# A change to a kernel

A Trainium2 kernel in raw Bass. Each change is traced through the code before it is run; then its result is given, and at the end why.

## The inputs

From the reference program:

~~~python
kernel_name = 'mk_perceiver_d1_seqx_r2_7116a6'
~~~

The reference program's inputs, by name, type and shape:

~~~text
x: float32 [1, 512, 512]
ctx_1024: float32 [1, 8192, 512]
L0_xattn_gamma_x: float32 [512]
L0_xattn_beta_x: float32 [512]
L0_xattn_gamma_l: float32 [512]
L0_xattn_beta_l: float32 [512]
L0_xattn_Wq: float32 [512, 512]
L0_xattn_Wkv: float32 [512, 1024]
L0_xattn_Wo: float32 [512, 512]
L0_attn_Wq: float32 [8, 512, 512]
L0_attn_bq: float32 [8, 512]
L0_attn_Wk: float32 [8, 512, 512]
L0_attn_bk: float32 [8, 512]
L0_attn_Wv: float32 [8, 512, 512]
L0_attn_bv: float32 [8, 512]
L0_attn_Wo: float32 [8, 512, 512]
L0_attn_bo: float32 [8, 512]
L0_attn_ln1_s: float32 [8, 512]
L0_attn_ln1_b: float32 [8, 512]
L0_attn_Wf1: float32 [8, 512, 2048]
L0_attn_bf1: float32 [8, 2048]
L0_attn_Wf2: float32 [8, 2048, 512]
L0_attn_bf2: float32 [8, 512]
L0_attn_ln2_s: float32 [8, 512]
L0_attn_ln2_b: float32 [8, 512]
L0_ffn_controller: float32 [512, 16, 4]
L0_ffn_f1: float32 [512, 16, 4, 64]
L0_ffn_f2: float32 [16, 4, 64, 512]
L0_ffn_bias: float32 [16, 4, 64]
~~~

## The kernel

This version passes the check below. Parts that the changes do not touch are left out, as marked.

~~~python
from contextlib import ExitStack
import numpy as np
import concourse.bass as bass
from concourse import mybir
F32 = mybir.dt.float32
F16 = mybir.dt.float16
BF16 = mybir.dt.bfloat16
ALU = mybir.AluOpType
ACT = mybir.ActivationFunctionType
AX_X = mybir.AxisListType.X
P = 128
TOK = 512
D = 512
TT = TOK // P
CH = D // P
HD = 64
PAIRS = D // (2 * HD)
CTX = 8192
BLK = 512
# ... lines 20 to 26 left out
F2, KQVO, F1 = 0, 4, 8
# ... lines 28 to 34 left out
def slots(w, first, count, dtype, width):
    flat = w[:, first:first + count].rearrange("p a c n -> p (a c n)")
    if dtype != w.dtype:
        flat = flat.bitcast(dtype)
# ... lines 39 to 46 left out
def latents_phase(k):
    nc = k.nc
    sems = []
    with ExitStack() as ctx:
        def sb(name, shape, dt):
            return ctx.enter_context(nc.sbuf_tensor(name, shape, dt))
        def sem(name):
            sems.append(nc.alloc_semaphore(name))
            return sems[-1]
# ... lines 56 to 74 left out
        tp = [ctx.enter_context(nc.psum_tensor(f"tp{i}", [P, TOK], F32)) for i in range(2)]
        mm = [ctx.enter_context(nc.psum_tensor(f"mm{i}", [P, 512], F32)) for i in range(4)]
# ... lines 77 to 87 left out
        with nc.Block() as block:
# ... lines 89 to 181 left out
            def _(act):
# ... lines 183 to 189 left out
                for p in range(PAIRS):
                    act.wait_ge(mm_ready, p + 1)
                    for s in range(2):
                        for half in range(2):
                            a.activation(k.q_hi[HD * half:HD * (half + 1), 2 * p + s, :],
                                         mm[p % 4][HD * s:HD * (s + 1), :], ACT.Copy,
                                         scale=HD ** -0.5).then_inc(hi_copied, 1)
# ... lines 197 to 250 left out
def context_phase(k):
    nc = k.nc
    with ExitStack() as ctx:
        def sb(name, shape, dt):
            return ctx.enter_context(nc.sbuf_tensor(name, shape, dt))
        def sem(name):
            return ctx.enter_context(nc.semaphore(name))
        def pb(name, shape, dt):
            return ctx.enter_context(nc.psum_tensor(name, shape, dt))
# ... lines 260 to 275 left out
        tp = [pb(f"c_tp{n}", [P, BLK], F32) for n in range(2)]
# ... lines 277 to 284 left out
        tp_ready, xt_hi_done, xt_lo_done = (sem(n) for n in ("c_tp_ready", "xt_hi_done", "xt_lo_done"))
# ... lines 286 to 308 left out
        with nc.Block() as block:
# ... lines 310 to 363 left out
            def _(dve):
# ... lines 365 to 384 left out
                def low(i, u, c):
                    b = 2 * i + u
                    dve.wait_ge(xt_hi_done, CH * b + c + 1)
                    v.tensor_tensor(xt_lo[u][:, c, :], tp[c % 2][:], xt_hi[u][:, c, :],
                                    ALU.subtract).then_inc(xt_lo_done, 1)
# ... lines 390 to 460 left out
            def _(act):
                a = nc.scalar
                def high(i, u, c):
                    b = 2 * i + u
                    act.wait_ge(tp_ready, CH * b + c + 1)
                    if not is_first(i) and c == 0:
                        act.wait_ge(v_ready, SUB * (b - 1))
                    a.activation(xt_hi[u][:, c, :], tp[c % 2][:], ACT.Copy).then_inc(xt_hi_done, 1)
# ... lines 469 to 504 left out
            def _(pe):
                t_ = nc.tensor
                def transposes(i, u, c):
                    b = 2 * i + u
                    pe.wait_ge(norm_done, SUB * b + SUB)
                    if not (is_first(i) and u == 0 and c < 2):
                        pe.wait_ge(xt_lo_done, CH * b + c - 1)
                    for t in range(SUB):
                        m = t_.transpose(tp[c % 2][:, t * P:(t + 1) * P], xn[:, t, c * P:(c + 1) * P], k.ident[:])
                    m.then_inc(tp_ready, 1)
                def project(i, u, t, out, off, back, free, ready):
                    b = 2 * i + u
                    n = SUB * b + t
                    pe.wait_ge(xt_lo_done, CH * b + CH)
                    if not (is_first(i) and u == 0 and t < back):
                        pe.wait_ge(free, n - back + 1)
                    rows = slice(t * P, (t + 1) * P)
                    for c in range(CH):
                        m = product3(t_, out[:], (xt_hi[u][:, c, rows], xt_lo[u][:, c, rows]),
                                     (k.wg_hi[:, c, off:off + D], k.wg_lo[:, c, off:off + D]),
                                     c == 0, c == CH - 1)
                    m.then_inc(ready, 1)
# ... lines 527 to 583 left out
def attention_phase(k):
# ... lines 585 to 588 left out
    with ExitStack() as ctx:
        def sb(name, shape, dt):
            return ctx.enter_context(nc.sbuf_tensor(name, shape, dt))
        def sem(name):
            return ctx.enter_context(nc.semaphore(name))
        def pb(name, shape, dt):
            return ctx.enter_context(nc.psum_tensor(name, shape, dt))
# ... lines 596 to 615 left out
        scores_ready, exp_done, pv_done = (sem(n) for n in ("scores_ready", "exp_done", "pv_done"))
# ... lines 617 to 625 left out
        with nc.Block() as block:
# ... lines 627 to 720 left out
            def _(dve):
# ... lines 722 to 726 left out
                def pair_max(p):
# ... lines 728 to 733 left out
                    v.tensor_scalar(rneg[:], rmax[:], -1.0 / M_UNIT, None, ALU.mult).then_inc(rneg_done, 1)
                def out_scale(p):
                    dve.wait_ge(out_copied, 2 * (p + 1))
                    v.reciprocal(o_inv, o_sum[p % 2]).then_inc(out_inv, 1)
                    dve.wait_ge(out_inv, p + 1)
                    v.tensor_tensor(o_t, o_raw[p % 2], o_inv, ALU.mult).then_inc(out_scaled, 1)
                def out_low(p):
                    dve.wait_ge(oh_done, p + 1)
                    v.tensor_tensor(k.o_lo[:, p, :], o_t, k.o_hi[:, p, :], ALU.subtract).then_inc(ol_done, 1)
# ... lines 743 to 747 left out
                for p in range(PAIRS):
# ... lines 749 to 753 left out
                    with dve.Fori(0, KB) as b:
                        for j in range(SUB):
# ... lines 756 to 758 left out
                            dve.wait_ge(exp_done, 2 + step + 1)
                            dve.wait_ge(dve_summed, P_BUFS + step)
                            v.tensor_tensor(sums[:, mine], sums[:, mine], probs[j][:, mine], ALU.add)\
# ... lines 762 to 772 left out
            def _(act):
                a = nc.scalar
                act.sem_inc(exp_done, 2)
                def row_maxima(p):
                    act.wait_ge(rows_ready, p + 1)
                    for s in range(2):
                        a.activation(k.q_lo[HD:HD + 1, 2 * p + s, :], side[HD * s:HD * s + 1, :],
                                     ACT.Copy).then_inc(rows_done, 1)
                def out_high(p):
                    act.wait_ge(out_scaled, p + 1)
                    a.activation(k.o_hi[:, p, :], o_t, ACT.Copy).then_inc(oh_done, 1)
                row_maxima(0)
                for p in range(PAIRS):
                    def exponentials(b):
                        for j in range(SUB):
# ... lines 788 to 792 left out
                            a.activation(probs[j][:], sc[j % 2][:], ACT.Exp).then_inc(exp_done, 1)
                    with act.Fori(0, KB - PIECES if p else KB) as b:
                        exponentials(b)
                    if p:
                        act.wait_ge(w_staged, 16 * STAGES * p)
                        with act.Fori(KB - PIECES, KB) as b:
                            exponentials(b)
                            n = b - (KB - PIECES)
                            a.activation(hi_pieces[:, bass.ds(4 * XWO + PIECES * (p - 1) + n, 1), :],
                                         staged_pieces[:, bass.ds(n, 1), :], ACT.Copy).then_inc(w_hi, 1)
# ... lines 803 to 807 left out
                    a.activation(o_sum[p % 2], side[:], ACT.Copy).then_inc(out_copied, 1)
                    a.activation(o_raw[p % 2], pv[:], ACT.Copy).then_inc(out_copied, 1)
# ... lines 810 to 813 left out
            def _(pe):
# ... lines 815 to 826 left out
                def scores(p, i, u, j):
# ... lines 828 to 830 left out
                    pe.wait_ge(exp_done, step + 1)
# ... lines 832 to 836 left out
                def weigh(p, i, u, j, last):
# ... lines 838 to 840 left out
                    pe.wait_ge(exp_done, 2 + step + 1)
                    for s in range(2):
                        rows = slice(s * HD, (s + 1) * HD)
                        m = t_.matmul(pv[rows, :], vb[slot][:, j, rows], probs[j][:, s * TOK:(s + 1) * TOK],
                                      start=False, stop=last)
# ... lines 846 to 856 left out
                def row_sums(p):
# ... lines 858 to 860 left out
                    for s in range(2):
                        m = t_.matmul(side[s * HD:(s + 1) * HD, :], k.ones[:, 0:HD],
                                      sums[:, s * TOK:(s + 1) * TOK], start=True, stop=True)
                    m.then_inc(sums_ready, 1)
                def block_steps(p, i, u, last):
                    for j in range(0, SUB, 2):
                        for n in range(2):
                            if j + 2 < SUB:
                                scores(p, i, u, j + 2 + n)
                            elif not last:
# ... lines 871 to 873 left out
                        for n in range(2):
                            weigh(p, i, u, j + n, last and j + n == SUB - 1)
# ... lines 876 to 896 left out
FF = 2048
FT = FF // P
EPS_LAYER = 1e-6
EPS_Z = 1e-6
# ... lines 901 to 910 stand in the diff
    with ExitStack() as ctx:
        def sb(name, shape, dt):
            return ctx.enter_context(nc.sbuf_tensor(name, shape, dt))
        def sem(name):
            return ctx.enter_context(nc.semaphore(name))
        def pb(name, shape, dt):
            return ctx.enter_context(nc.psum_tensor(name, shape, dt))
# ... lines 918 to 921 left out
        h_hi = sb("h_hi", [P, FT, TOK], F16)
        h_lo = k.h_lo
        hf = [sb(f"hf{n}", [P, 4, HALF], F32) for n in range(2)]
        key_t = h_hi[:, 0:8, :].rearrange("p a n -> p (a n)").bitcast(F32).rearrange("p (a n) -> p a n", a=CH)
# ... lines 926 to 938 stand in the diff
        cols = sb("cols", [P, LAYERS, COLS], F32)
        cur = sb("cur", [P, COLS], F32)
        stats = sb("l_stats", [P, TT, 6], F32)
# ... lines 942 to 960 stand in the diff
            "l_vec_in", "l_zeroed", "cols_ready", "cols_done", "cur_done"))
        bc_attn_in, bc_ff_in = sem("bc_attn_in"), sem("bc_ff_in")
# ... lines 963 to 970 stand in the diff
            "l_stats_done", "l_mv_done", "l_var_done", "l_rstd_done", "l_scaled", "normed"))
        tp_ready, xt_hi_done, xt_lo_done = (sem(n) for n in ("l_tp_ready", "l_xt_hi_done", "l_xt_lo_done"))
        f1_ready, f1_gelu, h_hi_done, h_lo_done = (sem(n) for n in ("f1_ready", "f1_gelu", "h_hi_done", "h_lo_done"))
        final_added, projected, stream_added = sem("final_added"), sem("projected"), sem("stream_added")
# ... lines 975 to 984 left out
        def source(l, c):
            if c < KQVO:
                w = k.wf2[l, c * D:(c + 1) * D, :]
            elif is_last(l):
                w = k.ef1[:, (c - KQVO) * D:(c - KQVO + 1) * D]
            elif c < F1:
                w = (k.wk, k.wq_l, k.wv, k.wo)[c - KQVO][l + 1]
            else:
                w = k.wf1[l + 1, :, (c - F1) * D:(c - F1 + 1) * D]
            return w.rearrange("(c p) n -> p c n", p=P)
        nc.clear_and_free_semaphores(k.spare_semaphores)
        with nc.Block() as block:
            @block.sync
            def _(sp):
# ... lines 999 to 1002 left out
                def broadcast(dst, vecs, l, done):
                    for n, b in enumerate(vecs):
                        sp.dma_start(dst[:, n, :], b[l].unsqueeze(0).to_broadcast([P, D])).then_inc(done, 16)
# ... lines 1006 to 1028 left out
            def _(pool):
                g = nc.gpsimd
                g.memset(vec_rows[96:128, 0, :], 0.0).then_inc(zeroed, 1)
                pool.wait_ge(zeroed, 1)
                def inverse_std(n, t):
                    pool.wait_ge(var_done, n + 1)
                    g.tensor_tensor(rstd[:, t:t + 1], var_eps[:, t:t + 1], k.neg_half[:, 0:1],
                                    ALU.pow).then_inc(rstd_done, 1)
# ... lines 1037 to 1059 stand in the diff
            @block.vector
            def _(dve):
                v = nc.vector
                def weight_low(done, slot, st, n):
                    dve.wait_ge(w_hi, done)
                    v.tensor_tensor(wt_lo[:, slot, n, :], stage[st][:, n, :], wt_hi[:, slot, n, :],
                                    ALU.subtract).then_inc(w_lo_dve, 1)
                def low(m, t):
                    dve.wait_ge(xt_hi_done, m + 1)
                    v.tensor_tensor(xt_lo[:, :, t * P:(t + 1) * P], tp[t % 2][:], xt_hi[:, :, t * P:(t + 1) * P],
                                    ALU.subtract).then_inc(xt_lo_done, 1)
                def tile_stats(m, t, src, eps):
# ... lines 1072 to 1076 left out
                    v.tensor_scalar(var_eps[:, t:t + 1], mv[:, t, 1:2], eps, None, ALU.add).then_inc(var_done, 1)
                def tile_bias(l, t, bank, bc):
                    dve.wait_ge(tok_ready, 2 * TT * l + t + 1)
                    v.tensor_tensor(pre[t % 2][:], bank, bc[:, 0, :], ALU.add).then_inc(tok_biased, 1)
                def tile_residual(l, t):
                    n, m, r = 2 * TT * l + t, TT + 2 * TT * l + t, t % TT
                    dve.wait_ge(tok_gelu, n + 1)
                    v.tensor_tensor(res[:, r, :], res[:, r, :], pre[t % 2][:], ALU.add).then_inc(tok_added, 1)
                    dve.wait_ge(tok_added, n + 1)
                    tile_stats(m, r, res[:, r, :], EPS_LAYER)
                def tile_norm(l, t, bc):
                    n, m, r = 2 * TT * l + t, TT + 2 * TT * l + t, t % TT
                    v.scalar_tensor_tensor(out=res[:, r, :], in0=res[:, r, :], scalar=mv[:, r, 0:1],
                                           in1=bc[:, 1, :], op0=ALU.subtract, op1=ALU.mult).then_inc(scaled, 1)
                    dve.wait_ge(scaled, n + 1)
                    dve.wait_ge(rstd_done, m + 1)
                    v.scalar_tensor_tensor(out=res[:, r, :], in0=res[:, r, :], scalar=rstd[:, r:r + 1],
                                           in1=bc[:, 2, :], op0=ALU.mult, op1=ALU.add).then_inc(normed, 1)
                def stream_stats(t):
                    dve.wait_ge(projected, t + 1)
                    v.tensor_tensor(k.x_sb[:, t, :], k.x_sb[:, t, :], mm[t][:], ALU.add).then_inc(stream_added, 1)
                    dve.wait_ge(stream_added, t + 1)
                    tile_stats(t, t, k.x_sb[:, t, :], EPS_OUTER)
                def stream_norm(t):
                    dve.wait_ge(rstd_done, t + 1)
                    v.tensor_scalar(res[:, t, :], k.x_sb[:, t, :], mv[:, t, 0:1], rstd[:, t:t + 1],
                                    ALU.subtract, ALU.mult).then_inc(normed, 1)
# ... lines 1104 to 1111 left out
                kq = tp[0][:, 0, 0:64].rearrange("p (a l c) -> p l a c", a=2, l=LAYERS)
                bv = tp[0][:, 0, 64:96].rearrange("p (l c) -> p l c", l=LAYERS)
                two = cols[:, :, NEG:NEG + 8].rearrange("p l (a c) -> p l a c", a=2)
                plus = cols[:, :, PLUS:PLUS + 8].rearrange("p l (a c) -> p l a c", a=2)
                v.tensor_scalar(two, kq, -1.0, None, ALU.mult).then_inc(cols_done, 1)
                v.tensor_scalar(plus, kq, 1.0, None, ALU.add).then_inc(cols_done, 1)
                v.tensor_copy(cols[:, :, BV:BV + 4], bv).then_inc(cols_done, 1)
                v.tensor_copy(cols[:, :, BF1:BF1 + FT],
                              tp[1][:, 0, :].rearrange("p (l c) -> p l c", l=LAYERS)).then_inc(cols_done, 1)
                stream_norm(3)
                for t in range(TT - 1):
                    low(t, t)
                dve.sem_inc(w_lo_dve, 32)
                dve.wait_ge(cols_done, 4)
                dve.sem_inc(tok_biased, 2)
                v.tensor_copy(cur[:], cols[:, 0, :]).then_inc(cur_done, 1)
                def body(l):
# ... lines 1129 to 1203 stand in the diff
                    tile_residual(l, 2)
                    tile_residual(l, 3)
                    tile_norm(l, 2, bc_attn)
                    tile_norm(l, 3, bc_attn)
                    low(m0 + 2, 2)
                    low(m0 + 3, 3)
                    for quarter in range(8):
                        half, q = quarter // 4, quarter % 4
                        dve.wait_ge(h_hi_done, 8 * l + quarter + 1)
                        v.tensor_tensor(h_lo[:, 4 * q:4 * q + 4, half * HALF:(half + 1) * HALF], hf[quarter % 2][:],
                                        h_hi[:, 4 * q:4 * q + 4, half * HALF:(half + 1) * HALF],
                                        ALU.subtract).then_inc(h_lo_done, 1)
                        for n in range(2):
                            piece = 2 * quarter + n
                            weight_low(32 + 48 * l + 16 + piece + 1, KQVO + piece // 4, stage_of(KQVO + piece // 4), piece % 4)
                    dve.wait_ge(bc_ff_in, 48 * l + 48)
# ... lines 1220 to 1225 stand in the diff
                        if t == 1 and not last:
                            dve.wait_ge(f1_gelu, 4 + 32 * l + 32)
# ... lines 1228 to 1235 stand in the diff
                                .then_inc(final_added, 1)
                over_layers(dve, body)
            @block.scalar
            def _(act):
                a = nc.scalar
                def weight_high(slot, st, n):
                    a.activation(wt_hi[:, slot, n, :], stage[st][:, n, :], ACT.Copy).then_inc(w_hi, 1)
                def high(m, t):
                    act.wait_ge(tp_ready, m + 1)
                    a.activation(xt_hi[:, :, t * P:(t + 1) * P], tp[t % 2][:], ACT.Copy).then_inc(xt_hi_done, 1)
                def tile_gelu(l, t):
                    act.wait_ge(tok_biased, 2 + 2 * TT * l + t + 1)
                    a.activation(pre[t % 2][:], pre[t % 2][:], ACT.Gelu_apprx_tanh).then_inc(tok_gelu, 1)
                for t in range(TT - 1):
                    high(t, t)
                act.sem_inc(w_hi, 32)
                act.sem_inc(f1_gelu, 4)
                def body(l):
                    last = is_last(l)
                    m0 = TT + 2 * TT * l
                    def chunk_piece(c, n):
# ... lines 1257 to 1282 stand in the diff
                    high(m0 + 1, 1)
                    tile_gelu(l, 2)
                    tile_gelu(l, 3)
                    def hidden(j):
# ... lines 1287 to 1290 left out
                        a.activation(hf[quarter % 2][:, f % 4, :], mm[j % 4][:, 0:HALF], ACT.Gelu_apprx_tanh,
                                     bias=cur[:, BF1 + f:BF1 + f + 1]).then_inc(f1_gelu, 1)
                        if j % 4 == 3:
                            half, q = quarter // 4, quarter % 4
                            act.wait_ge(f1_gelu, 4 + 32 * l + j + 1)
                            a.activation(h_hi[:, 4 * q:4 * q + 4, half * HALF:(half + 1) * HALF], hf[quarter % 2][:],
                                         ACT.Copy).then_inc(h_hi_done, 1)
                            for n in range(2):
                                piece = 2 * quarter + n
                                if piece == 0:
# ... lines 1301 to 1317 stand in the diff
                t_ = nc.tensor
                def transposes(m, t):
                    pe.wait_ge(normed, m + 1)
                    if not (isinstance(m, int) and m < 2):
                        pe.wait_ge(xt_lo_done, m - 1)
                    for c in range(CH):
                        x = t_.transpose(tp[t % 2][:, c, :], res[:, t, c * P:(c + 1) * P], k.ident[:])
                    x.then_inc(tp_ready, 1)
                for t in range(TT):
                    rows = slice(t * P, (t + 1) * P)
                    for c in range(PAIRS):
                        x = product3(t_, mm[t][:], (k.o_hi[:, c, rows], k.o_lo[:, c, rows]),
# ... lines 1330 to 1333 left out
                t_.transpose(tp[0][:, 0, :], vec_rows[:, 0, :], k.ident[:])
                t_.transpose(tp[1][:, 0, :], vec_rows[:, 1, :], k.ident[:]).then_inc(cols_ready, 1)
                pe.wait_ge(cols_done, 4)
                for t in range(TT - 1):
                    transposes(t, t)
                def body(l):
                    last = is_last(l)
# ... lines 1341 to 1400 stand in the diff
                        pe.wait_ge(f1_gelu, 32 * l + j + 1)
                        project(mm[j % 4], F1 + f // 4, f % 4, 2 * half, 2, f1_ready)
                    pe.wait_ge(w_lo_pool, 16 * l + 16)
                    for t in range(TT):
                        rows = slice(t * P, (t + 1) * P)
# ... lines 1406 to 1417 stand in the diff
GROUPS = TOK // NE
TILE_GROUPS = P // NE
EP = EX // 2
QUADS = EX * GROUPS // P
C_GROUP, C_HALF, C_TIE, C_COLS = 0, 8, 72, 88
def expert_phase(k):
    nc = k.nc
    with ExitStack() as ctx:
        def sb(name, shape, dt):
            return ctx.enter_context(nc.sbuf_tensor(name, shape, dt))
        def sem(name):
            return ctx.enter_context(nc.semaphore(name))
        def pb(name, shape, dt):
            return ctx.enter_context(nc.psum_tensor(name, shape, dt))
# ... lines 1432 to 1478 left out
        def slot(m):
            return F2 + m if m < 4 else KQVO + m - 4
        with nc.Block() as block:
# ... lines 1482 to 1501 left out
            def _(pool):
# ... lines 1503 to 1510 left out
                for m in range(4):
                    pool.wait_ge(staged[m % 2], 16 * (m // 2 + 1))
                    for n in range(4):
                        pool.wait_ge(w_hi, 4 * m + n + 1)
                        g.tensor_tensor(wt_lo[:, slot(m), n, :], stage[m % 2][:, n, :], wt_hi[:, slot(m), n, :],
                                        ALU.subtract).then_inc(w_lo_pool, 1)
            @block.vector
            def _(dve):
# ... lines 1519 to 1524 left out
                for t in range(TT):
                    dve.wait_ge(mv_done, t + 1)
                    v.tensor_scalar(var_eps[:, t:t + 1], mv[:, t, 1:2], EPS_OUTER, None, ALU.add).then_inc(var_done, 1)
                for t in range(TT):
                    dve.wait_ge(rstd_done, t + 1)
                    v.tensor_scalar(f[:, t, :], k.x_sb[:, t, :], mv[:, t, 0:1], rstd[:, t:t + 1],
                                    ALU.subtract, ALU.mult).then_inc(normed, 1)
                dve.wait_ge(c_in, 48)
                dve.wait_ge(ctl_hi_done, 1)
                v.tensor_tensor(ctl_lo[:], ctl[:], ctl_hi[:], ALU.subtract).then_inc(ctl_lo_done, 1)
                dve.wait_ge(bias_ready, 1)
                v.tensor_copy(bias_cols[:], work[3][:, 0:EP]).then_inc(bias_done, 1)
                for c in range(CH):
                    dve.wait_ge(ft_hi_done, c + 1)
                    v.tensor_tensor(ft_lo[:, c, :], work[c % 2][:], ft_hi[:, c, :], ALU.subtract).then_inc(ft_lo_done, 1)
                for t in range(TT):
                    dve.wait_ge(fr_hi_done, t + 1)
                    v.tensor_tensor(f_lo[:, t, :], f[:, t, :], f_hi[:, t, :], ALU.subtract).then_inc(fr_lo_done, 1)
                dve.wait_ge(logits_ready, 1)
                grouped = logits.rearrange("e (g t) -> e g t", t=NE)
                v.tensor_tensor(grouped, work[2][0:EX, :].rearrange("e (g t) -> e g t", t=NE),
                                cst[0:EX, C_TIE:C_TIE + NE].unsqueeze(1).to_broadcast([EX, GROUPS, NE]),
                                ALU.add).then_inc(logits_done, 1)
# ... lines 1548 to 1557 left out
                for t in range(TT):
                    v.tensor_tensor(spread[:, t, :, t * TILE_GROUPS:(t + 1) * TILE_GROUPS],
                                    pick[:, t, :].unsqueeze(2).to_broadcast([P, EX, TILE_GROUPS]),
                                    cst[:, C_GROUP:C_GROUP + TILE_GROUPS].unsqueeze(1).to_broadcast([P, EX, TILE_GROUPS]),
                                    ALU.mult).then_inc(spread_done, 1)
                for n in range(TT * CH):
# ... lines 1564 to 1566 left out
                    v.tensor_tensor(sel_lo[:, c, :, groups], work[n % 4][:].rearrange("p (e g) -> p e g", g=TILE_GROUPS),
                                    sel_hi[:, c, :, groups], ALU.subtract).then_inc(sel_lo_done, 1)
                for b in range(EP // 8):
                    dve.wait_ge(inner_ready, 8 * (b + 1))
                    v.tensor_tensor(inner[b % 2], work[2 + b % 2][:].rearrange("p (a n) -> p a n", a=8),
                                    bias_cols[:, 8 * b:8 * b + 8].unsqueeze(2).to_broadcast([P, 8, 2 * GROUPS]),
                                    ALU.add).then_inc(inner_biased, 1)
                    dve.wait_ge(inner_biased, b + 1)
                    v.scalar_tensor_tensor(out=inner[b % 2], in0=inner[b % 2], scalar=0.0,
                                           in1=cst[:, C_HALF:C_HALF + 2 * GROUPS].unsqueeze(1).to_broadcast([P, 8, 2 * GROUPS]),
                                           op0=ALU.max, op1=ALU.mult).then_inc(inner_relu, 1)
                    dve.wait_ge(in_hi_done, b + 1)
                    v.tensor_tensor(in_lo[:, 8 * b:8 * b + 8, :], inner[b % 2], in_hi[:, 8 * b:8 * b + 8, :],
                                    ALU.subtract).then_inc(in_lo_done, 1)
# ... lines 1581 to 1716 left out
def perceiver_kernel(nc, args, out):
# ... lines 1718 to 1741 left out
    with ExitStack() as ctx:
        def sb(name, shape, dt):
            return ctx.enter_context(nc.sbuf_tensor(name, shape, dt))
# ... lines 1745 to 1747 left out
        k.ones = sb("ones", [P, P], F32)
# ... lines 1749 to 1753 left out
        with nc.sbuf_tensor("h_lo", [P, FT, TOK], BF16) as k.h_lo, ExitStack() as xattn:
            def xsb(name, shape, dt):
                return xattn.enter_context(nc.sbuf_tensor(name, shape, dt))
# ... lines 1757 to 1803 left out
~~~

## The check

Each version is built for the chip and then run in the instruction-level simulator with its race detector on. The run must end, and the outputs must be finite and agree with the reference within bounds. A version can fail by a data race, a semaphore race, a deadlock, NaN or inf, wrong values, a read of memory that it has not written, or a refusal by the build. The simulator fills memory that was never written with NaN and refuses most reads of bytes that still belong to an earlier tile.

## Change 1, to the kernel above

~~~diff
--- before.py
+++ after.py
@@ -901,10 +901,10 @@
 HALF = TOK // 2
 NQ = FF // D
 K_, Q_, V_ = 0, 1, 2
-GROUP_ORDER = ([(K_, at, half) for half in range(2) for at in range(4)]
-               + [(w, at, half) for w in (Q_, V_) for at in range(4) for half in range(2)])
-SECOND = 4
-LAST_TILE = 2
+GROUPS_LAYER = 3 * CH
+KS_EPS_MAX = 2.0 ** 46
+KS_MIN = 1e-30
+SECOND_TILES = (8, 10)
 NEG, PLUS, BV, BF1, COLS = 0, 8, 16, 20, 36
 def layers_phase(k):
     nc = k.nc
@@ -926,13 +926,11 @@
         qry_t = h_hi[:, 8:16, :].rearrange("p a n -> p (a n)").bitcast(F32).rearrange("p (a n) -> p a n", a=CH)
         val_hi = h_lo[:, 0:4, :].bitcast(F16)
         val_lo = h_lo[:, 4:8, :]
-        den = [hf[n][:, 0:2, :].rearrange("p a n -> p (a n)") for n in range(2)]
-        inv = [hf[n][:, 2:4, :].rearrange("p a n -> p (a n)") for n in range(2)]
-        kv_prod = [h_lo[:, n:n + 1, :].rearrange("p a n -> p (a n)").bitcast(F32) for n in (12, 15)]
-        relu_t = [h_lo[:, 13 + n:14 + n, :].rearrange("p a n -> p (a n)").bitcast(F32) for n in range(2)]
-        exp_t = [sb(f"exp_t{n}", [P, HALF], F32) for n in range(2)]
+        relu_t = [h_lo[:, 8 + 2 * n:10 + 2 * n, :].rearrange("p a n -> p (a n)").bitcast(F32) for n in range(2)]
+        kv_prod = h_lo[:, 12:14, :].rearrange("p a n -> p (a n)").bitcast(F32)
         res = k.res
         pre = [sb(f"pre{n}", [P, D], F32) for n in range(2)]
+        exp_t = pre
         bc_attn = sb("bc_attn", [P, 3, D], F32)
         bc_ff = sb("bc_ff", [P, 3, D], F32)
         vec_rows = sb("vec_rows", [P, 2, P], F32)
@@ -942,19 +940,18 @@
         mv = sb("l_mv", [P, TT, 2], F32)
         var_eps = sb("l_var_eps", [P, TT], F32)
         rstd = sb("l_rstd", [P, TT], F32)
-        ks_part = sb("ks_part", [P, CH, 2], F32)
-        kv_part = sb("kv_part", [P, CH, 2], F32)
         ks = sb("ks", [P, CH], F32)
+        ks_eps = sb("ks_eps", [P, CH], F32)
+        ks_neg = sb("ks_neg", [P, CH], F32)
+        ks_neg_inv = sb("ks_neg_inv", [P, CH], F32)
         kv = sb("kv", [P, CH], F32)
+        kv_neg = sb("kv_neg", [P, CH], F32)
         mm = [pb(f"l_mm{n}", [P, D], F32) for n in range(4)]
         tok = [pb(f"l_tok{n}", [P, D], F32) for n in range(2)]
         tp = [pb(f"l_tp{n}", [P, CH, P], F32) for n in range(2)]
-        def half_of(b):
-            return b[:, 0:2, :].rearrange("p a n -> p (a n)") if b in tp else b[:, 0:HALF]
-        def bank(g):
-            return mm[g] if g < 4 else [tok[0], tok[1], tp[0]][g - 4] if g < 7 else mm[(g - 7) % 4]
-        def bank_freed(g):
-            return g - 6 if g < 11 else g - 3
+        def flat(b):
+            return b[:].rearrange("p a n -> p (a n)") if b in tp else b[:]
+        group_bank = mm + [tok[0], tok[1], tp[0], mm[0]] + [mm[1], mm[2], mm[3], mm[0]]
         attn_out = [tp[n][:].rearrange("p c n -> p (c n)") for n in range(2)] + [t[:] for t in tok]
         staged = [sem(f"staged{n}") for n in range(STAGES)]
         vec_in, zeroed, cols_ready, cols_done, cur_done = (sem(n) for n in (
@@ -963,8 +960,9 @@
         w_hi, w_lo_dve, w_lo_pool = sem("w_hi"), sem("w_lo_dve"), sem("w_lo_pool")
         proj_ready, relu_done, exp_done, exp_rounded, proj_used = (sem(n) for n in (
             "proj_ready", "relu_done", "l_exp_done", "exp_rounded", "proj_used"))
-        ks_done, den_done, inv_done, qz_done, kv_done, val_hi_done, val_lo_done = (sem(n) for n in (
-            "ks_done", "den_done", "inv_done", "qz_done", "kv_done", "val_hi_done", "val_lo_done"))
+        ks_ready, ks_negated, ks_inverted, log_done, rest_done, kv_ready, val_done, val_hi_done, val_lo_done = (
+            sem(n) for n in ("ks_ready", "ks_negated", "ks_inverted", "log_done", "rest_done", "kv_ready", "val_done",
+                             "val_hi_done", "val_lo_done"))
         tok_ready, tok_biased, tok_gelu, tok_added = (sem(n) for n in (
             "tok_ready", "tok_biased", "tok_gelu", "tok_added"))
         stats_done, mv_done, var_done, rstd_done, scaled, normed = (sem(n) for n in (
@@ -1037,23 +1035,13 @@
                 for t in range(TT):
                     inverse_std(t, t)
                 def body(l):
-                    pool.wait_ge(proj_ready, 24 * l + 1)
                     def f2_low(c):
                         for n in range(4):
                             pool.wait_ge(w_hi, 32 + 48 * l + 4 * c + n + 1)
                             g.tensor_tensor(wt_lo[:, c, n, :], stage[stage_of(c)][:, n, :], wt_hi[:, c, n, :],
                                             ALU.subtract).then_inc(w_lo_pool, 1)
-                    def weighted(at):
-                        pool.wait_ge(inv_done, 4 * l + at + 1)
-                        g.tensor_tensor(qry_t[:, at, :], qry_t[:, at, :], inv[at % 2], ALU.mult).then_inc(qz_done, 1)
-                    f2_low(0)
-                    f2_low(1)
-                    weighted(0)
-                    weighted(1)
-                    weighted(2)
-                    f2_low(2)
-                    weighted(3)
-                    f2_low(3)
+                    for c in range(4):
+                        f2_low(c)
                     for t in range(2 * TT):
                         inverse_std(TT + 2 * TT * l + t, t % TT)
                 over_layers(pool, body)
@@ -1129,75 +1117,57 @@
                     last = is_last(l)
                     m0 = TT + 2 * TT * l
                     dve.wait_ge(cur_done, l + 1)
-                    def elu1(g, dst, **kw):
-                        which, at, half = GROUP_ORDER[g]
-                        dve.wait_ge(exp_done, 16 * l + g + 1)
-                        v.tensor_scalar(exp_t[g % 2][:], exp_t[g % 2][:], -1.0, 1.0, ALU.add, ALU.add).then_inc(exp_rounded, 1)
-                        dve.wait_ge(exp_rounded, 16 * l + g + 1)
-                        v.scalar_tensor_tensor(out=dst[:, at, half * HALF:(half + 1) * HALF],
-                                               in0=half_of(bank(g)),
+                    def elu1(i, dst, **kw):
+                        which, at = i // CH, i % CH
+                        dve.wait_ge(exp_done, 2 * CH * l + i + 1)
+                        v.tensor_scalar(exp_t[i % 2][:], exp_t[i % 2][:], -1.0, 1.0, ALU.add, ALU.add).then_inc(exp_rounded, 1)
+                        dve.wait_ge(exp_rounded, 2 * CH * l + i + 1)
+                        v.scalar_tensor_tensor(out=dst[:, at, :], in0=flat(group_bank[i]),
                                                scalar=cur[:, PLUS + 4 * which + at:PLUS + 4 * which + at + 1],
-                                               in1=exp_t[g % 2][:], op0=ALU.add, op1=ALU.max, **kw).then_inc(proj_used, 1)
-                    def inverse(at):
-                        dve.wait_ge(proj_used, 24 * l + 8 + 2 * at + 2)
-                        v.tensor_scalar(den[at % 2], qry_t[:, at, :], ks[:, at:at + 1], EPS_Z,
-                                        ALU.mult, ALU.add).then_inc(den_done, 1)
-                        dve.wait_ge(den_done, 4 * l + at + 1)
-                        if at >= 2:
-                            dve.wait_ge(qz_done, 4 * l + at - 1)
-                        v.reciprocal(inv[at % 2], den[at % 2]).then_inc(inv_done, 1)
+                                               in1=exp_t[i % 2][:], op0=ALU.add, op1=ALU.max, **kw).then_inc(proj_used, 1)
+                    def key_sums():
+                        dve.wait_ge(proj_used, GROUPS_LAYER * l + CH)
+                        v.tensor_scalar(ks_eps[:], ks[:], 1.0 / EPS_Z, KS_EPS_MAX, ALU.mult, ALU.min).then_inc(ks_ready, 1)
+                        v.tensor_scalar(ks_neg[:], ks[:], KS_MIN, -1.0, ALU.max, ALU.mult).then_inc(ks_negated, 1)
+                        dve.wait_ge(ks_negated, l + 1)
+                        v.reciprocal(ks_neg_inv[:], ks_neg[:]).then_inc(ks_inverted, 1)
                     def value_sum(at):
-                        for half in range(2):
-                            g = 16 + 2 * at + half
-                            dve.wait_ge(proj_ready, 24 * l + g + 1)
-                            v.scalar_tensor_tensor(out=kv_prod[half], in0=half_of(bank(g)),
-                                                   scalar=cur[:, BV + at:BV + at + 1],
-                                                   in1=key_t[:, at, half * HALF:(half + 1) * HALF],
-                                                   op0=ALU.add, op1=ALU.mult,
-                                                   accum_out=kv_part[:, at, half:half + 1]).then_inc(proj_used, 1)
-                        dve.wait_ge(proj_used, 24 * l + 16 + 2 * at + 2)
-                        v.tensor_tensor(kv[:, at:at + 1], kv_part[:, at, 0:1], kv_part[:, at, 1:2],
-                                        ALU.add).then_inc(kv_done, 1)
+                        i = 2 * CH + at
+                        dve.wait_ge(proj_ready, GROUPS_LAYER * l + i + 1)
+                        v.scalar_tensor_tensor(out=kv_prod, in0=flat(group_bank[i]), scalar=cur[:, BV + at:BV + at + 1],
+                                               in1=key_t[:, at, :], op0=ALU.add, op1=ALU.mult,
+                                               accum_out=kv[:, at:at + 1]).then_inc(proj_used, 1)
+                        dve.wait_ge(proj_used, GROUPS_LAYER * l + i + 1)
+                        dve.wait_ge(ks_inverted, l + 1)
+                        v.tensor_tensor(kv_neg[:, at:at + 1], kv[:, at:at + 1], ks_neg_inv[:, at:at + 1],
+                                        ALU.mult).then_inc(kv_ready, 1)
+                        dve.wait_ge(kv_ready, CH * l + at + 1)
+                        dve.wait_ge(rest_done, CH * l + at + 1)
+                        v.tensor_scalar(qry_t[:, at, :], qry_t[:, at, :], -1.0, kv_neg[:, at:at + 1],
+                                        ALU.add, ALU.mult).then_inc(val_done, 1)
                     def value_low(at):
-                        dve.wait_ge(val_hi_done, 4 * l + at + 1)
-                        v.scalar_tensor_tensor(out=val_lo[:, at, :], in0=qry_t[:, at, :], scalar=kv[:, at:at + 1],
-                                               in1=val_hi[:, at, :], op0=ALU.mult, op1=ALU.subtract).then_inc(val_lo_done, 1)
-                    for g in range(8):
-                        if g == LAST_TILE:
-                            low(m0 - 1, TT - 1)
-                        which, at, half = GROUP_ORDER[g]
-                        elu1(g, key_t, accum_out=ks_part[:, at, half:half + 1])
-                    dve.wait_ge(proj_used, 24 * l + 8)
-                    v.tensor_tensor(ks[:], ks_part[:, :, 0], ks_part[:, :, 1], ALU.add).then_inc(ks_done, 1)
-                    elu1(8, qry_t)
-                    elu1(9, qry_t)
-                    dve.wait_ge(ks_done, l + 1)
-                    inverse(0)
-                    elu1(10, qry_t)
-                    elu1(11, qry_t)
-                    inverse(1)
-                    elu1(12, qry_t)
-                    elu1(13, qry_t)
-                    inverse(2)
-                    elu1(14, qry_t)
-                    elu1(15, qry_t)
-                    value_sum(0)
-                    inverse(3)
-                    value_sum(1)
-                    value_low(0)
-                    value_sum(2)
-                    value_low(1)
-                    value_sum(3)
-                    value_low(2)
-                    value_low(3)
+                        dve.wait_ge(val_hi_done, CH * l + at + 1)
+                        v.tensor_tensor(val_lo[:, at, :], qry_t[:, at, :], val_hi[:, at, :],
+                                        ALU.subtract).then_inc(val_lo_done, 1)
+                    low(m0 - 1, TT - 1)
+                    for at in range(CH):
+                        elu1(at, key_t, accum_out=ks[:, at:at + 1])
+                    key_sums()
+                    for at in range(CH):
+                        elu1(CH + at, qry_t)
+                    for at in range(CH):
+                        value_sum(at)
+                        if at:
+                            value_low(at - 1)
+                    value_low(CH - 1)
                     dve.wait_ge(bc_attn_in, 48 * l + 48)
                     tile_bias(l, 0, attn_out[0], bc_attn)
                     tile_residual(l, 0)
                     tile_bias(l, 1, attn_out[1], bc_attn)
                     tile_norm(l, 0, bc_attn)
                     tile_residual(l, 1)
+                    low(m0 + 0, 0)
                     tile_norm(l, 1, bc_attn)
-                    low(m0 + 0, 0)
                     low(m0 + 1, 1)
                     tile_bias(l, 2, attn_out[2], bc_attn)
                     tile_bias(l, 3, attn_out[3], bc_attn)
@@ -1220,6 +1190,8 @@
                     for t in range(TT):
                         for n in range(4):
                             weight_low(32 + 48 * l + 32 + 4 * t + n + 1, F1 + t, stage_of(F1 + t), n)
+                        if t and not last:
+                            low(m0 + TT + t - 1, t - 1)
                         tile_bias(l, TT + t, tok[t % 2][:], bc_ff)
                         tile_residual(l, TT + t)
                         tile_norm(l, TT + t, bc_ff)
@@ -1228,8 +1200,6 @@
                             dve.sem_inc(passed, 1)
                             v.tensor_copy(cur[:], cols[:, bass.ds(l + 1, 1), :].rearrange("p a n -> p (a n)"))\
                                 .then_inc(cur_done, 1)
-                        if t and not last:
-                            low(m0 + TT + t - 1, t - 1)
                         if last:
                             dve.wait_ge(normed, m0 + TT + t + 1)
                             v.tensor_tensor(k.x_sb[:, t, :], k.x_sb[:, t, :], res[:, t, :], ALU.add)\
@@ -1257,26 +1227,58 @@
                         if n == 0:
                             act.wait_ge(staged[stage_of(c)], 64 * l + 16 * (c // STAGES + 1))
                         weight_high(c, stage_of(c), n)
+                    def elu_parts(i):
+                        which, at = i // CH, i % CH
+                        act.wait_ge(proj_ready, GROUPS_LAYER * l + i + 1)
+                        a.activation(relu_t[i % 2], flat(group_bank[i]), ACT.Relu, scale=-1.0,
+                                     bias=cur[:, NEG + 4 * which + at:NEG + 4 * which + at + 1]).then_inc(relu_done, 1)
+                        act.wait_ge(relu_done, 2 * CH * l + i + 1)
+                        if i >= 2:
+                            act.wait_ge(proj_used, GROUPS_LAYER * l + i - 1)
+                        a.activation(exp_t[i % 2][:], relu_t[i % 2], ACT.Exp, scale=-1.0).then_inc(exp_done, 1)
+                    def rest(at):
+                        act.wait_ge(ks_ready, l + 1)
+                        act.wait_ge(proj_used, GROUPS_LAYER * l + CH + at + 1)
+                        a.activation(qry_t[:, at, :], qry_t[:, at, :], ACT.Ln, scale=ks_eps[:, at:at + 1],
+                                     bias=k.ones[:, 0:1]).then_inc(log_done, 1)
+                        act.wait_ge(log_done, CH * l + at + 1)
+                        a.activation(qry_t[:, at, :], qry_t[:, at, :], ACT.Exp, scale=-1.0).then_inc(rest_done, 1)
+                    def value_high(at):
+                        act.wait_ge(val_done, CH * l + at + 1)
+                        a.activation(val_hi[:, at, :], qry_t[:, at, :], ACT.Copy).then_inc(val_hi_done, 1)
+                    nc.scalar.preload_act_table_set("natural_log_exp_and_others")
+                    for n in range(4):
+                        chunk_piece(F2, n)
+                    high(m0 - 1, TT - 1)
                     act.wait_ge(cur_done, l + 1)
-                    for g in range(16):
-                        if g == LAST_TILE:
-                            high(m0 - 1, TT - 1)
-                        which, at, half = GROUP_ORDER[g]
-                        act.wait_ge(proj_ready, 24 * l + g + 1)
-                        a.activation(relu_t[g % 2], half_of(bank(g)), ACT.Relu, scale=-1.0,
-                                     bias=cur[:, NEG + 4 * which + at:NEG + 4 * which + at + 1]).then_inc(relu_done, 1)
-                        act.wait_ge(relu_done, 16 * l + g + 1)
-                        if g >= 2:
-                            act.wait_ge(proj_used, 24 * l + g - 1)
-                        a.activation(exp_t[g % 2][:], relu_t[g % 2], ACT.Exp, scale=-1.0).then_inc(exp_done, 1)
-                        if g >= 4:
-                            chunk_piece(F2 + (g - 4) // 4, g % 4)
-                    for at in range(CH):
-                        chunk_piece(F2 + 3, at)
-                        act.wait_ge(kv_done, 4 * l + at + 1)
-                        act.wait_ge(qz_done, 4 * l + at + 1)
-                        a.activation(val_hi[:, at, :], qry_t[:, at, :], ACT.Copy,
-                                     scale=kv[:, at:at + 1]).then_inc(val_hi_done, 1)
+                    for n in range(2):
+                        chunk_piece(F2 + 1, n)
+                    elu_parts(0)
+                    elu_parts(1)
+                    chunk_piece(F2 + 1, 2)
+                    elu_parts(2)
+                    chunk_piece(F2 + 1, 3)
+                    elu_parts(3)
+                    elu_parts(4)
+                    chunk_piece(F2 + 2, 0)
+                    elu_parts(5)
+                    rest(0)
+                    elu_parts(6)
+                    rest(1)
+                    elu_parts(7)
+                    rest(2)
+                    rest(3)
+                    nc.scalar.preload_act_table(ACT.Gelu_apprx_tanh)
+                    for n in range(1, 4):
+                        chunk_piece(F2 + 2, n)
+                    value_high(0)
+                    chunk_piece(F2 + 3, 0)
+                    chunk_piece(F2 + 3, 1)
+                    value_high(1)
+                    chunk_piece(F2 + 3, 2)
+                    chunk_piece(F2 + 3, 3)
+                    value_high(2)
+                    value_high(3)
                     tile_gelu(l, 0)
                     tile_gelu(l, 1)
                     high(m0 + 0, 0)
@@ -1301,17 +1303,17 @@
                                     act.wait_ge(tok_ready, 2 * TT * l + TT)
                                 chunk_piece(KQVO + piece // 4, piece % 4)
                     for j in range(32):
-                        if j == 6:
+                        if j == SECOND_TILES[0]:
                             high(m0 + 2, 2)
-                        if j == 8:
+                        if j == SECOND_TILES[1]:
                             high(m0 + 3, 3)
                         hidden(j)
                     for t in range(TT):
                         for n in range(4):
                             chunk_piece(F1 + t, n)
-                        tile_gelu(l, TT + t)
                         if t and not last:
                             high(m0 + TT + t - 1, t - 1)
+                        tile_gelu(l, TT + t)
                 over_layers(act, body)
             @block.tensor
             def _(pe):
@@ -1341,60 +1343,57 @@
                     m0 = TT + 2 * TT * l
                     def project(out, chunk, at, first, count, ready=None):
                         toks, cols_ = slice(first * P, (first + count) * P), slice(at * P, (at + 1) * P)
-                        out = half_of(out)[:, (first % 2) * P:(first % 2 + count) * P]
+                        base = first % 2 if chunk >= F1 else first
+                        out = flat(out)[:, base * P:(base + count) * P]
                         for c in range(CH):
                             x = product3(t_, out, (wt_hi[:, chunk, c, cols_], wt_lo[:, chunk, c, cols_]),
                                          (xt_hi[:, c, toks], xt_lo[:, c, toks]), c == 0, c == CH - 1)
                         if ready is not None:
                             x.then_inc(ready, 1)
                     pe.wait_ge(w_lo_dve, 32 * l + 16)
-                    pe.wait_ge(xt_lo_done, m0 - 2)
+                    pe.wait_ge(xt_lo_done, m0 - 1)
                     pe.wait_ge(f1_gelu, 32 * l + 4)
-                    for g in range(SECOND):
-                        which, at, half = GROUP_ORDER[g]
-                        project(bank(g), KQVO + which, at, 2 * half, 2, proj_ready)
+                    for at in range(CH):
+                        if at == CH - 1:
+                            transposes(m0 - 1, TT - 1)
+                        project(group_bank[at], KQVO + K_, at, 0, TT - 1)
+                    pe.wait_ge(xt_lo_done, m0)
+                    for at in range(CH):
+                        project(group_bank[at], KQVO + K_, at, TT - 1, 1, proj_ready)
                     pe.wait_ge(tok_biased, 2 * TT * l + 2)
-                    pe.wait_ge(xt_lo_done, m0 - 1)
-                    for g in range(SECOND, 8):
-                        if g == 6:
-                            transposes(m0 - 1, TT - 1)
-                        if g == 7:
-                            pe.wait_ge(proj_used, 24 * l + bank_freed(g))
-                        project(bank(g), KQVO + K_, g - SECOND, 2, 1)
-                    pe.wait_ge(xt_lo_done, m0)
-                    for g in range(SECOND, 8):
-                        project(bank(g), KQVO + K_, g - SECOND, 3, 1, proj_ready)
-                    for g in range(8, 24):
-                        which, at, half = GROUP_ORDER[g]
-                        pe.wait_ge(proj_used, 24 * l + bank_freed(g))
-                        project(bank(g), KQVO + which, at, 2 * half, 2, proj_ready)
+                    for i in range(CH, GROUPS_LAYER):
+                        if i >= CH + 3:
+                            used = i - CH - 2 if i < GROUPS_LAYER - 1 else 2 * CH
+                            pe.wait_ge(proj_used, GROUPS_LAYER * l + used)
+                        project(group_bank[i], KQVO + i // CH, i % CH, 0, TT, proj_ready)
                     def attention_out(t, c):
                         rows = slice(t * P, (t + 1) * P)
                         x = product3(t_, attn_out[t], (val_hi[:, c, rows], val_lo[:, c, rows]),
                                      (wt_hi[:, KQVO + 3, c, :], wt_lo[:, KQVO + 3, c, :]), c == 0, c == CH - 1)
                         if c == CH - 1:
                             x.then_inc(tok_ready, 1)
+                    for t, c in ((0, 0), (0, 1), (0, 2), (1, 0), (0, 3), (1, 1), (1, 2), (1, 3)):
+                        pe.wait_ge(val_lo_done, CH * l + c + 1)
+                        attention_out(t, c)
+                    pe.wait_ge(tok_biased, 2 * TT * l + 2)
                     for c in range(CH):
-                        pe.wait_ge(val_lo_done, 4 * l + c + 1)
-                        for t in range(2):
-                            attention_out(t, c)
-                    pe.wait_ge(tok_biased, 2 * TT * l + 2)
-                    for t in range(2, TT):
-                        for c in range(CH):
-                            attention_out(t, c)
+                        attention_out(2, c)
+                    attention_out(3, 0)
                     transposes(m0 + 0, 0)
+                    for c in range(1, CH):
+                        attention_out(3, c)
                     transposes(m0 + 1, 1)
                     pe.wait_ge(w_lo_dve, 32 * l + 32)
-                    pe.wait_ge(proj_used, 24 * l + 24)
+                    pe.wait_ge(proj_used, GROUPS_LAYER * l + GROUPS_LAYER)
                     for t in range(2):
                         pe.wait_ge(xt_lo_done, m0 + t + 1)
                         for f in range(4):
                             project(mm[f], F1, f, t, 1, f1_ready if t else None)
                     for j in range(4, 32):
                         half, f = j // FT, j % FT
-                        if j == 6:
+                        if j == SECOND_TILES[0]:
                             transposes(m0 + 2, 2)
-                        if j == 8:
+                        if j == SECOND_TILES[1]:
                             transposes(m0 + 3, 3)
                         if j == FT:
                             pe.wait_ge(xt_lo_done, m0 + 4)
@@ -1406,12 +1405,12 @@
                         pe.wait_ge(tok_biased, 2 * TT * l + TT + t + 1)
                         pe.wait_ge(h_lo_done, 8 * l + (4 if t < 2 else 8))
                         for f in range(FT):
+                            if f == 10 and t and not last:
+                                transposes(m0 + TT + t - 1, t - 1)
                             x = product3(t_, tok[t % 2][:], (h_hi[:, f, rows], h_lo[:, f, rows]),
                                          (wt_hi[:, F2 + f // 4, f % 4, :], wt_lo[:, F2 + f // 4, f % 4, :]),
                                          f == 0, f == FT - 1)
                         x.then_inc(tok_ready, 1)
-                        if t and not last:
-                            transposes(m0 + TT + t - 1, t - 1)
                 over_layers(pe, body)
 NE, ES, ESZ = 16, 4, 64
 EX = NE * ES
~~~

### Trace

1. Hunks in order.
- Constants: `GROUPS_LAYER` = 12, `SECOND_TILES` = (8, 10) in place of 6 and 8.
- Buffers: `den`, `inv` go; `relu_t` moves to h_lo 8..11, `kv_prod` to 12..13; `exp_t = pre`.
- Small tiles ks_eps, ks_neg, kv_neg; full-bank groups through `group_bank`; new semaphores.
- Pool: the `proj_ready` wait and `weighted` go.
- DVE: 12 groups, `key_sums`, new `value_sum`; `low` moves in the attention tail and in the FF2 loop.
- ACT: new `elu_parts`, `rest`, `value_high`; F2 pieces come earlier; `high` moves; j tests become 8 and 10.
- PE: new group waits, attention order, transposes at j = 8 and 10 and at f = 10.

2. Sizes. `relu_t` takes 2*512 bf16 = 2048 bytes = 512 fp32 at slots 8-9 and 10-11; `kv_prod` takes 12-13; val_hi 0..3 and val_lo 4..7. These are disjoint. `pre` is [P, 512] fp32, which matches a group. exp_t is removed and hf stays, so space shrinks apart from a few columns.

3. PSUM groups. `group_bank` is mm0-3, tok0, tok1, tp0, mm0, then mm1, mm2, mm3, mm0. Does PE overwrite a live bank? i=7 waits proj_used 12l+1 (group 0 used), i=8 waits +2, i=9 +3, i=10 +4, and i=11 takes 2*CH = 8, so group 7 has left mm0. tok0 and tok1 are covered by `tok_biased, 2 * TT * l + 2`. tp0 is covered by `xt_lo_done, m0`. K columns 0:384 finish in a bank before columns 384:512 start; the Trainium skill's PSUM page says `first_mm` clears bits, not data, so the first part survives. This closes.

4. `exp_t = pre`: is pre still read when Exp writes it? In layer l, `high(m0 - 1, TT - 1)` comes before `elu_parts(0)`. It needs tp_ready m0, hence normed m0, hence the tile_norm that follows the last `tile_residual` reading pre. Within the layer, Exp i waits proj_used 12l+i-1, which is elu1(i-2). `tile_bias(l, 0)` follows value_sum's wait on proj_used. This closes.

5. Pool without `proj_ready`, and ACT writing F2 slot 0 at the head of the body. The old readers are the PE's FF2 matmuls. The last `tile_gelu(l, TT + 3)` of the previous layer waits tok_biased, whose `tile_bias` waits tok_ready after x at t=3. ACT therefore starts F2 after PE has left it, and Pool follows through `w_hi`. The w_hi order is F2 pieces 0-3, F2+1 0-3, F2+2 0 then 1-3, F2+3 0-3: 16 in chunk order. This closes.

6. Key and value chain. ks is written by elu1 0..3, and `key_sums` waits proj_used 12l+4. ks_neg is waited for before reciprocal. `rest(at)` waits ks_ready and proj_used 12l+4+at+1, then Ln, log_done, Exp, rest_done. `value_sum(at)` waits kv_ready and rest_done before rewriting qry_t. The value is (1/(1+q·ks/eps) - 1)·(-kv/ks) = q·kv/(q·ks+eps), so the algebra holds. ACT reaches rest(3) without needing any value group: rest(0) needs proj_used 5, rest(3) needs 8. PE meanwhile feeds groups up to 11. No cycle appears here.

7. Attention tail. PE does tiles 0 and 1, tile 2, `attention_out(3, 0)`, then `transposes(m0 + 0, 0)`, which waits normed m0+1. DVE reaches `tile_norm(l, 0)` after tile_bias 0 and 1 and residual 0, needing tok_ready up to 8l+2, which is already given. `low(m0 + 0, 0)` then needs `high(m0 + 0, 0)`, which follows tile_gelu 0 and 1. This closes.

8. FF2 loop, t=1: PE at f=10 waits normed m0+5, given by tile_norm(l, 4), which precedes. ACT does high, then gelu; DVE does low, then tile_bias 5. At t=3 the counts are m0+7, by the same chain. The transposes use a tp bank and the open group a tok bank. This closes.

9. `SECOND_TILES`. Before the change, ACT ran `high(m0 + 2, 2)` at j=6 and `high(m0 + 3, 3)` at j=8, each before `hidden(j)`. Now they run at 8 and 10. Can that delay a producer that hidden(8) needs?
hidden(j) writes `hf[quarter % 2][:, f % 4, :]`. The quarter advances every four j, since the Copy into h_hi follows `j % 4 == 3`. Trips j=0..3 fill hf0 (quarter 0), j=4..7 fill hf1, and j=8 starts quarter 2, back in hf0.
The other reader of hf0 is DVE: `v.tensor_tensor(h_lo[...], hf[quarter % 2][:], h_hi[...], ALU.subtract).then_inc(h_lo_done, 1)` with quarter 0. So hidden(8) may write only after h_lo_done reaches 8l+1.

10. Where does DVE stand then? Its order is tile_norm 2, tile_norm 3, `low(m0 + 2, 2)`, `low(m0 + 3, 3)`, then `for quarter in range(8)`. `low(m0 + 3, 3)` waits `xt_hi_done, m + 1` = m0+4. That increment comes only from `high(m0 + 3, 3)`, now placed before hidden(10) on ACT, behind hidden(8) and hidden(9).
The cycle is: ACT at hidden(8) needs DVE's quarter 0; DVE's quarter 0 is behind low(m0+3); low(m0+3) needs high(m0+3); high(m0+3) is behind hidden(8) on ACT.
With the old number 8, high(m0+3) came just before hidden(8), so the old placement was the latest that could work.

11. Does ACT really wait there? Lines 1287 to 1290, the head of `hidden`, are left out, and they would hold the wait. The passing version reuses hf0 at j=8 without a race. ACT must therefore be ordered after DVE's quarter 0 by some path, whether direct on h_lo_done or through PE or a weight stage. Every such path includes DVE's quarter-0 subtract, which sits behind low(m0+3). Could printed waits give that order otherwise? The PE wait `f1_gelu, 32 * l + j + 1` at j=8 only means hidden(4) is done, and f1_ready orders PE to ACT. Neither involves DVE. A separate wait in the elided head is therefore the consistent reading, and it closes the cycle. If no wait existed, the write would race instead, also in the old version, which passed.

12. Could PE break the cycle? Its transposes(m0+2) at j=8 need normed m0+3, and it stops at j=10 for `xt_lo_done` m0+2. ACT does high(m0+2) at j=8 and DVE does low(m0+2), so xt_lo_done reaches m0+3. PE passes j=8 and 9, issues transposes(m0+3), and tp_ready reaches m0+4. ACT never gets to consume it. The block remains in the first layer on every schedule.

13. Weighing. Banks, aliases, slot reuse, the Ln/Exp algebra and the moved transposes all close. The moved `high(m0 + 3, 3)` forms a cycle between ACT and DVE at j=8 of layer 0, through the two hf buffers. It is certain given the ordering that the passing version must have. The forecast is a deadlock.

Verdict before the run: it deadlocks (chance of passing: 5 in 100).

### Result

The version deadlocked.

~~~text
DeadlockException: Deadlock detected!
simulate(): machine quiescent with 32 timeline(s) still parked — deadlock:
  core 0 I-5232: parked on SemWait { wait: SyncWait { sync_type: semaphore, id: 195, ant_name: Some("w_lo_dve"), wait_mode: sem_ge_reg, wait_value: None, wait_reg: Some("SP_tmp_5229") }, receive_overhead_ns: 0 }
  core 0 I-5425: parked on SemWait { wait: SyncWait { sync_type: semaphore, id: 217, ant_name: Some("l_var_done"), wait_mode: sem_ge_reg, wait_value: None, wait_reg: Some("Pool_tmp_5422") }, receive_overhead_ns: 35 }
  core 0 I-5748: parked on SemWait { wait: SyncWait { sync_type: semaphore, id: 222, ant_name: Some("l_xt_hi_done"), wait_mode: sem_ge_reg, wait_value: None, wait_reg: Some("DVE_tmp_5612") }, receive_overhead_ns: 7 }
  core 0 I-6503: parked on SemWait { wait: SyncWait { sync_type: semaphore, id: 227, ant_name: Some("h_lo_done"), wait_mode: sem_ge_reg, wait_value: None, wait_reg: Some("Activation_tmp_6324") }, receive_overhead_ns: 4 }
  core 0 I-7556: parked on SemWait { wait: SyncWait { sync_type: semaphore, id: 225, ant_name: Some("f1_gelu"), wait_mode: sem_ge_reg, wait_value: None, wait_reg: Some("PE_tmp_7553") }, receive_overhead_ns: 29 }
[cut]
~~~

## Trying a fix

Steps 9 to 11 hold: Activation is parked on `h_lo_done`, DVE on `l_xt_hi_done`, and PE on `f1_gelu` behind them. Threshold values sit in registers and the message is cut. `SECOND_TILES = (8, 10)` sets it off; the second `high` must precede `hidden(8)`.

~~~diff
--- before.py
+++ after.py
@@ -905,5 +905,5 @@
 KS_EPS_MAX = 2.0 ** 46
 KS_MIN = 1e-30
-SECOND_TILES = (8, 10)
+SECOND_TILES = (6, 8)
 NEG, PLUS, BV, BF1, COLS = 0, 8, 16, 20, 36
 def layers_phase(k):
~~~

With 6 and 8, `high(m0 + 3, 3)` runs before `hidden(8)`, so DVE can pass `low(m0 + 3, 3)` and free hf0. PE reads the same tuple, so its transposes move along and both orders stay matched. All other parts of the change remain. The risk is a second fault in code not yet reached: the moved FF2 transposes, the later layers' wait counts, or the accuracy of the Ln and Exp form. Their printed counts close. Chance of passing: 88 in 100.

The patched version passed the check.

The run confirms that restoring 6 and 8 ends the deadlock and that no second fault shows; the patched version was not run on a chip. The patch cures the fault. It gives up the later placement of the second tiles: 8 is needed for `high(m0 + 3, 3)`, but the printed lines do not require 6 for `high(m0 + 2, 2)`. The passing run does not prove each other hunk alone.

## Why change 1 failed

The deciding rule is in the code: a count that only a later instruction of the same stream can lead to never arrives. Before the change the literal test `j == 8` protected these lines, since it put the second `high` ahead of the first reuse of a buffer. A chip would hang too (not run): the Trainium skill's hang guide lists unsatisfiable semaphore waits as a cause.

The trace in hindsight. Steps 9 and 10 decided it. Step 12 is false where it says PE "stops at j=10 for `xt_lo_done` m0+2": `transposes(m0 + 3, 3)` waits for m - 1 = m0 + 2, which `low(m0 + 1, 1)` has already given and which PE had already waited for in the t = 1 projections. PE goes on and likely parks at j = 12, where it wants 13 and the count is 4 + 8 = 12. Step 11 inferred the wait from the left-out head of `hidden`; the message confirms that ACT waits on `h_lo_done`, so its open choice of a path through PE or a weight stage is settled. The lines with that wait and its threshold are not printed, so its place at `hidden(8)` is inferred from the reuse of hf0, and the passing patch agrees with it.

To carry over. When an instruction is moved later past uses of a double buffer on one engine, find the first trip that reuses a buffer, and check whether the consumer that frees it is queued behind a wait on the moved instruction.
